# A change to a kernel

A Trainium2 kernel in raw Bass for eight cores. Each change is traced through the code before it is run; then its result is given, and at the end why.

## The inputs

From the reference program:

~~~python
kernel_name = 'mk_sandwich_d1_jaxref_r8_811da1'
~~~

The reference program's inputs, by name, type and shape, before any split over the cores:

~~~text
L0_attn_x: float32 [4, 1024, 128]
L0_attn_w_attn: float32 [384, 128]
L0_attn_b_attn: float32 [384]
L0_attn_w_proj: float32 [128, 128]
L0_attn_b_proj: float32 [128]
L0_attn_w_assign: float32 [64, 128]
L0_ffn_ln1_g: float32 [128]
L0_ffn_ln1_b: float32 [128]
L0_ffn_w_qkv: float32 [128, 384]
L0_ffn_b_qkv: float32 [384]
L0_ffn_w_o: float32 [128, 128]
L0_ffn_b_o: float32 [128]
L0_ffn_ln2_g: float32 [128]
L0_ffn_ln2_b: float32 [128]
L0_ffn_gate_w: float32 [128, 8]
L0_ffn_gate_b: float32 [8]
L0_ffn_W1: float32 [8, 128, 512]
L0_ffn_b1: float32 [8, 512]
L0_ffn_W2: float32 [8, 512, 128]
L0_ffn_b2: float32 [8, 128]
~~~

## The kernel

This version passes the check below. Parts that the changes do not touch are left out, as marked.

~~~python
import struct
from typing import Callable
from dataclasses import dataclass
import concourse.bass as bass
from concourse import mybir
from contextlib import ExitStack
P = 128
B, T, C = 4, 1024, 128
CORES = 8
OWN = B * T // CORES
H, D = 16, 8
HG, J = 4, 4
NT, NOWN = T // P, OWN // P
NCL, GS = 64, 32
# ... lines 15 to 20 left out
PARTS = 3
PAIRS = [(1, 3), (1, 2), (1, 1), (2, 1), (3, 1), (2, 2)]
ROWS = len(PAIRS) * D
KROWS = ROWS + PARTS
MASKS = 64
MAX0, MAX1 = MASKS + ROWS, MASKS + KROWS
NOCT = P // NTPC
# ... lines 28 to 45 left out
class Chain:
    def __init__(self, eng, sem, n=0):
        self.eng, self.sem, self.n = eng, sem, n
    def __call__(self, ins):
        self.n += 1
        ins.then_inc(self.sem, 1)
        self.eng.wait_ge(self.sem, self.n)
class Buffers:
    pass
def program(nc, A, out):
    ctx = ExitStack()
    v = Buffers()
    with ctx:
        def sb(name, shape, dt=fp32):
            return ctx.enter_context(nc.sbuf_tensor(name, shape, dt))
        v.sem = lambda name: ctx.enter_context(nc.semaphore(name))
# ... lines 62 to 66 left out
        v.ps = ctx.enter_context(nc.psum_tensor("ps", [P, 8, 512], fp32))
        v.ident, v.identb = sb("ident", [P, P]), sb("identb", [P, P], bf16)
        v.X = sb("X", [P, NT, C])
        v.XN = sb("XN", [P, NT, C])
        v.Z = sb("Z", [P, NOWN, C])
        v.hT = sb("hT", [P, T])
        v.Qst = sb("Qst", [P, 2, HG, J, 512], bf16)
        v.Kst = sb("Kst", [P, HG, J, TK], bf16)
        v.K2 = v.Qst[:, 0, :, :, :].rearrange("p g j n -> p g (j n)").rearrange("p g (j n) -> p g j n", j=2)
        v.Q2 = sb("Q2", [P, HG, 2 * OWN], bf16)
        v.Vst = sb("Vst", [P, NT, H, HW])
        v.Vcl = sb("Vcl", [P, H // 2, 2 * HW])
        work = sb("work", [P, 2 * (T + TK) + PARTS * (T + TK) // 2])
        place = [0]
        def carve(n):
            place[0] += n
            return work[:, place[0] - n:place[0]]
        v.QF, v.QR, v.KF, v.KR = (carve(w) for w in (T, T, TK, TK))
        v.Qp = carve(PARTS * T // 2).bitcast(bf16).rearrange("p (a n) -> p a n", a=PARTS)
        v.Kp = carve(PARTS * TK // 2).bitcast(bf16).rearrange("p (a n) -> p a n", a=PARTS)
        place[0] = 0
        v.ring = [carve(512) for _ in range(8)]
        v.Osb = [carve(512) for _ in range(2)]
        v.rec = carve(4 * J)
        v.hid = v.ring
        v.w1, v.w2 = sb("w1", [P, 3 * C]), sb("w2", [P, 3 * C])
        v.wp, v.wo = sb("wp", [P, C]), sb("wo", [P, C])
        v.bprow, v.borow = sb("bprow", [P, C]), sb("borow", [P, C])
# ... lines 95 to 97 left out
        v.QF2, v.QR2, v.KF2, v.KR2 = (sb(n, [P, 512]) for n in ("QF2", "QR2", "KF2", "KR2"))
        v.Qp2, v.Kp2 = (sb(n, [P, PARTS, 512], bf16) for n in ("Qp2", "Kp2"))
        v.b1T = sb("b1T", [P, E, FC])
        v.b2b = sb("b2b", [P, E, C])
        v.gw, v.gbrow, v.iota = sb("gw", [P, E]), sb("gbrow", [P, E]), sb("iota", [P, E])
        tabs = sb("tabs", [P, TABS])
        place[0] = 0
        def table(n):
            place[0] += n
            return tabs[:, place[0] - n:place[0]]
        v.tabs = tabs
        v.cols, v.qtab, v.ktab, v.ctab, v.ind = (table(n) for n in (8, GS, 2 * KSPAN, NCL, NOCT))
        (v.BQ1, v.BK1, v.BQ2, v.BK2, v.G1, v.B1, v.G2, v.B2) = range(8)
        v.bvrow = sb("bvrow", [P, 2, C])
        v.eps, v.eps2 = sb("eps", [P, 1]), sb("eps2", [P, 1])
        v.load_tables = lambda act: act.add_instruction(mybir.InstLoadActFuncSet(
            name=nc.get_next_instruction_name(), act_func_set_id=LN_AND_EXP, ins=[], outs=[]))
        v.stat, v.mv = sb("stat", [P, NT, 6]), sb("mv", [P, NT, 2])
        v.small, v.shift1 = sb("small", [P, 10, NT]), sb("shift1", [P, NT])
        v.lg, v.wt = sb("lg", [P, NT]), sb("wt", [P, NT])
        v.sm, v.wT, v.sm2 = sb("sm", [NT, P]), sb("wT", [NT, P]), sb("sm2", [NT, 2, E])
        v.fill = sb("fill", [P, 512], bf16)
        v.Aw, v.cxT = sb("Aw", [P, NCL]), sb("cxT", [P, P])
        v.Mneg, v.Mres = ([sb(f"{n}{i}", [P, J * 4]) for i in range(2)] for n in ("Mneg", "Mres"))
        v.Mhalf = sb("Mhalf", [P, 2, HG, J * 4])
        v.Mpart = [sb(f"Mpart{i}", [P, PARTS * J * 4], bf16) for i in range(2)]
        v.MT = [sb(f"MT{i}", [PARTS * J * 4, P], bf16) for i in range(2)]
        v.was = sb("was", [P, NT, C])
        v.Y = v.was
        v.GL, v.red = sb("GL", [P, 6, NOWN, E]), sb("red", [P, 7, NOWN])
        v.EW = sb("EW", [P, NOWN, E])
        v.late = v.sem("late_loaded")
        v.experts_in = v.sem("experts_loaded")
        v.mask_loaded, v.maxima_set = v.sem("masks_loaded"), v.sem("maxima_rows_loaded")
# ... lines 132 to 138 stand in the diff
        v.rows2_set = v.sem("stage2_maxima_rows_set")
        v.stacked2 = [[v.sem(f"stack2_{h}_{g}_loaded") for g in range(HG)] for h in range(2)]
        names = {n: v.sem(f"p2_{n}") for n in Prepare2.NAMES}
        first, second = (Prepare2(v, n, names) for n in range(2))
        stages = [prepare1(A, v), attend1(A, v, first), attend2(A, v, first, second), route(v), experts(v, out)]
        with nc.Block() as block:
            @block.sync
            def _(sp):
                for stage in stages:
                    stage.sync(sp)
            @block.scalar
            def _(act):
                for stage in stages:
                    stage.scalar(act)
            @block.gpsimd
            def _(pool):
                for stage in stages:
                    stage.gpsimd(pool)
            @block.vector
            def _(dve):
# ... lines 159 to 161 left out
            def _(pe):
# ... lines 163 to 175 left out
        last = dve.bn_stats(v.stat[:, t, :], src(t))
    chain(last)
    for t in range(n):
        last = dve.bn_aggr(v.mv[:, t, :], v.stat[:, t, :])
# ... lines 180 to 182 left out
def keep_busy(pe, v, i, n):
    for _ in range(n):
        pe.matmul(v.ps[:, i, :], v.fill[:, 0:P], v.fill[:, :], start=True, stop=True)
def sliding(ap, at, n, step, width):
    a = ap[:, at:at + width]
    return bass.AP(a.tensor, a.offset, [a.ap[0], [step, n], [1, width]])
def inverse_root(act, logged, n, log, out, variance, eps, scale=1.0):
    act.activation(log, variance, ACT.Ln, bias=eps[:, 0:1], scale=scale).then_inc(logged, 1)
    act.wait_ge(logged, n)
    return act.activation(out, log, ACT.Exp, scale=-0.5)
def prepare1(A, v):
    S = {n: v.sem(f"p1_{n}") for n in (
        "fill", "x0", "x1", "ident", "w1", "was", "tabs", "bv", "const", "chain", "aggr", "log", "root", "norm", "turned", "hT",
        "q_ps", "k_ps", "v_ps", "lg", "lgT", "shifted", "ex", "wT", "wback", "aw", "cx_ps", "cx", "ck",
        "qf", "kf", "qr", "kr", "kc", "values")}
    qm, km = A["c_qrows"].bitcast(bf16), A["c_krows"].bitcast(bf16)
    cols = lambda n: slice(n * 512, n * 512 + 512)
# ... lines 200 to 217 left out
    def store(eng, n):
        for a in range(PARTS):
            eng.wait_ge(ready["q", a], n + 1)
            store_part(eng, v.q1_dram[n], 0, a, v.Qp[:, a, cols(n)]).then_inc(v.q_stored[n], 16)
            eng.wait_ge(ready["k", a], n + 1)
            store_part(eng, v.k1_dram[n], 1, a, v.Kp[:, a, cols(n)]).then_inc(v.k_stored[n], 16)
    def copy_query_masks(act, g):
        first = 0 if g else 1
        act.activation(v.Qst[0:MASKS, 0, g, first:J], over(v.Qst[0:MASKS, 0, 0, 0, :], J - first), ACT.Copy)
    def copy_key_masks(act, g):
        first = 0 if g else 1
        act.activation(v.Kst[0:MASKS, g, first:J].bitcast(fp32), over(v.Kst[0:MASKS, 0, 0, :].bitcast(fp32), J - first),
                       ACT.Copy).then_inc(v.masked0, 1)
    def scalar(act):
        v.load_tables(act)
        for n in range(2):
            act.wait_ge(S["aggr"], n + 1)
            inverse_root(act, S["log"], n + 1, v.small[:, 0, n * 4:n * 4 + 4], v.small[:, 1, n * 4:n * 4 + 4],
                         v.mv[:, n * 4:n * 4 + 4, 1], v.eps).then_inc(S["root"], 1)
            act.wait_ge(S["turned"], n + 1)
            act.activation(v.hT[:, cols(n)], v.ps[:, n, :], ACT.Copy).then_inc(S["hT"], 1)
# ... lines 239 to 242 left out
        for n in range(2):
            act.wait_ge(S["qf"], n + 1)
            act.activation(v.Qp[:, 0, cols(n)], v.QF[:, cols(n)], ACT.Copy).then_inc(ready["q", 0], 1)
            act.wait_ge(S["kf"], n + 1)
            act.activation(v.Kp[:, 0, cols(n)], v.KF[:, cols(n)], ACT.Copy).then_inc(ready["k", 0], 1)
            if n == 0:
                act.wait_ge(S["shifted"], 1)
                act.activation(v.wT[:, :], v.sm[:, :], ACT.Exp).then_inc(S["ex"], 1)
                copy_key_masks(act, 0)
            else:
                act.wait_ge(S["cx_ps"], 1)
                act.activation(v.cxT[:, :].rearrange("p (a c) -> p a c", a=2), over(v.ps[:, 1, 0:NCL], 2), ACT.Copy)\
                   .then_inc(S["cx"], 1)
            act.wait_ge(S["qr"], n + 1)
            act.activation(v.Qp[:, 1, cols(n)], v.QR[:, cols(n)], ACT.Copy).then_inc(ready["q", 1], 1)
            act.wait_ge(S["kr"], n + 1)
            act.activation(v.Kp[:, 1, cols(n)], v.KR[:, cols(n)], ACT.Copy).then_inc(ready["k", 1], 1)
        for a in range(PARTS):
            act.wait_ge(v.kc_ready, a + 1)
            store_part(act, v.c1_dram, 1, a, v.Kp[:, a, T:TK]).then_inc(v.c_stored, 16)
        copy_query_masks(act, 1)
        copy_key_masks(act, 1)
        store(act, 1)
# ... lines 266 to 275 stand in the diff
        chain(pool.memset(v.Vcl[:, :, :], 0.0))
        chain(pool.memset(v.Vst[:, :, :, D:D + 1], 1.0))
        chain(pool.memset(v.Vcl[0:64, :, D:D + 1], 1.0))
        chain(pool.memset(v.Vcl[64:P, :, HW + D:HW + D + 1], 1.0))
        pool.wait_ge(S["values"], 1)
    def vector(dve):
        chain = Chain(dve, S["chain"])
        dve.memset(v.fill[:, :], 1.0).then_inc(S["fill"], 1)
        dve.memset(v.eps[:, :], EPS)
        dve.memset(v.eps2[:, :], EPS * EPS)
        for n in range(2):
            half = range(n * 4, n * 4 + 4)
            dve.wait_ge(S[f"x{n}"], 16)
            for t in half:
                last = dve.bn_stats(v.stat[:, t, :], v.X[:, t, :])
            chain(last)
            for t in half:
                last = dve.bn_aggr(v.mv[:, t, :], v.stat[:, t, :])
            last.then_inc(S["aggr"], 1)
            dve.wait_ge(S["root"], n + 1)
            for t in half:
                dve.tensor_scalar(v.XN[:, t, :], v.X[:, t, :], v.mv[:, t, 0:1], v.small[:, 1, t:t + 1],
                                  ALU.subtract, ALU.mult).then_inc(S["norm"], 1)
        dve.wait_ge(S["was"], 16)
        dve.wait_ge(S["norm"], NT)
        chain(dve.tensor_tensor(v.was[:, :, :], v.was[:, :, :], v.XN[:, :, :], ALU.mult))
        dve.tensor_reduce(v.lg[:, :], v.was[:, :, :], AX.X, ALU.add).then_inc(S["lg"], 1)
        def value_q(n):
            dve.wait_ge(S["q_ps"], n + 1)
            dve.scalar_tensor_tensor(grouped(v.QF[:, cols(n)]), grouped(v.ps[:, 2 + n, :]), v.cols[:, v.BQ1:v.BQ1 + 1],
                                     over(v.qtab, NG // 2), ALU.add, ALU.mult).then_inc(S["qf"], 1)
        def value_k(n):
            dve.wait_ge(S["k_ps"], n + 1)
            dve.scalar_tensor_tensor(grouped(v.KF[:, cols(n)]), grouped(v.ps[:, 4 + n, :]), v.cols[:, v.BK1:v.BK1 + 1],
                                     sliding(v.ktab, n * KSPAN, NG // 2, NCPG, GS), ALU.add, ALU.mult).then_inc(S["kf"], 1)
        def rest_q(n):
            dve.wait_ge(ready["q", 0], n + 1)
            dve.wait_ge(S["qf"], n + 1)
            dve.tensor_tensor(v.QR[:, cols(n)], v.QF[:, cols(n)], v.Qp[:, 0, cols(n)], ALU.subtract).then_inc(S["qr"], 1)
        def rest_k(n):
            dve.wait_ge(ready["k", 0], n + 1)
            dve.wait_ge(S["kf"], n + 1)
            dve.tensor_tensor(v.KR[:, cols(n)], v.KF[:, cols(n)], v.Kp[:, 0, cols(n)], ALU.subtract).then_inc(S["kr"], 1)
        def last_q(n):
            dve.wait_ge(ready["q", 1], n + 1)
            dve.wait_ge(S["qr"], n + 1)
            dve.tensor_tensor(v.Qp[:, 2, cols(n)], v.QR[:, cols(n)], v.Qp[:, 1, cols(n)], ALU.subtract)\
               .then_inc(ready["q", 2], 1)
        def last_k(n):
            dve.wait_ge(ready["k", 1], n + 1)
            dve.wait_ge(S["kr"], n + 1)
# ... lines 327 to 339 left out
        chain(dve.tensor_reduce(v.sm2[:, 1, :], wT, AX.X, ALU.add))
# ... lines 341 to 353 left out
        chain(dve.scalar_tensor_tensor(KC, v.ps[:, 4, 0:NCL], v.cols[:, v.BK1:v.BK1 + 1], v.ctab, ALU.add, ALU.mult))
# ... lines 355 to 368 left out
        dve.tensor_tensor(v.Vst[:, :, :, 0:D], bank(v, 6).rearrange("p (t h d) -> p t h d", t=NT, h=H),
                          over(v.bvrow[:, 0, :].rearrange("p (h d) -> p h d", h=H), NT), ALU.add)
        for i in range(2):
            rows = slice(64 * i, 64 * i + 64)
            pairs = lambda ap: ap.rearrange("p (k i d) -> p k i d", i=2, d=D)[:, :, i, :]
            last = dve.tensor_tensor(v.Vcl[rows, :, HW * i:HW * i + D], pairs(v.ps[rows, 4, P:2 * P]),
                                     pairs(v.bvrow[rows, 0, :]), ALU.add)
        last.then_inc(S["values"], 1)
    def tensor(pe):
# ... lines 378 to 380 left out
        for n in range(2):
            for t in range(n * 4, n * 4 + 4):
                pe.wait_ge(S["norm"], t + 1)
                last = pe.transpose(v.ps[:, n, t % 4 * C:t % 4 * C + C], v.XN[:, t, :], v.ident[:, :])
# ... lines 385 to 389 left out
            pe.wait_ge(S["hT"], n + 1)
            pe.matmul(v.ps[:, 2 + n, :], v.w1[:, 0:C], v.hT[:, cols(n)], start=True, stop=True).then_inc(S["q_ps"], 1)
            pe.matmul(v.ps[:, 4 + n, :], v.w1[:, C:2 * C], v.hT[:, cols(n)], start=True, stop=True).then_inc(S["k_ps"], 1)
        for t in range(NT):
            last = pe.matmul(v.ps[:, 6 + t // 4, t % 4 * C:t % 4 * C + C], v.hT[:, t * P:t * P + P],
                             v.w1[:, 2 * C:3 * C], start=True, stop=True)
        last.then_inc(S["v_ps"], 1)
        pe.wait_ge(S["wT"], 1)
        pe.transpose(v.ps[:, 0, 2 * P:2 * P + NT], v.sm[:, :], v.ident[0:NT, 0:NT]).then_inc(S["wback"], 1)
        pe.wait_ge(S["aw"], 1)
        for t in range(NT):
            at = t * NOCT
            last = pe.matmul(v.ps[:, 1, at:at + NOCT], v.XN[:, t, :], v.Aw[:, at:at + NOCT], start=True, stop=True)
        last.then_inc(S["cx_ps"], 1)
        pe.wait_ge(S["kf"], 1)
        pe.wait_ge(S["cx"], 1)
        pe.matmul(v.ps[:, 4, 0:NCL], v.w1[:, C:2 * C], v.cxT[:, 0:NCL], start=True, stop=True)
        pe.matmul(v.ps[:, 4, P:2 * P], v.cxT[:, :], v.w1[:, 2 * C:3 * C], start=True, stop=True).then_inc(S["ck"], 1)
        pe.wait_ge(S["qf"], 2)
        keep_busy(pe, v, 3, 36)
    return Stage(sync, scalar, gpsimd, vector, tensor)
STACKED = slice(MASKS, MASKS + ROWS)
STACKED_MAXIMA = [slice(64 * i + ROWS, 64 * i + KROWS) for i in range(2)]
def head_rows(dram, gs):
# ... lines 414 to 423 stand in the diff
def store_part(eng, dram, side, a, src):
    at = [i for i, pair in enumerate(PAIRS) if pair[side] == a + 1]
    step = at[1] - at[0] if len(at) > 1 else 1
    return eng.dma_start(dram[:, at[0]:at[-1] + 1:step, :], over(src, len(at)))
def late_loads(A, v):
    return [(v.bvrow[:, 1, :], A["b_v2"].partition_broadcast(P)), (v.w2[:, :], A["w_qkv2"]),
            (v.wp[:, :], A["w_proj"]), (v.wo[:, :], A["w_o"]),
            (v.bprow[:, :], A["b_proj"].partition_broadcast(P)), (v.borow[:, :], A["b_o"].partition_broadcast(P)),
            (v.gw[:, :], A["gate_w"]),
            (v.gbrow[:, :], A["gate_b"].partition_broadcast(P)), (v.iota[:, :], A["c_iota"]),
            (v.b1T[:, :, :], A["b1T"]), (v.b2b[:, :, :].rearrange("p e c -> p (e c)"), A["b2"].partition_broadcast(P))]
def expert_loads(A, v):
    return [(v.W1[:, :, :], A["W1"].rearrange("e p f -> p e f")),
            (v.W2[:, :, :, :].rearrange("p e f c -> p (e f) c"), A["W2"].rearrange("e (f p) c -> p (e f) c", p=P))]
def attend1(A, v, prepare):
    S = {n: v.sem(f"a1_{n}") for n in (
        "s1_full", "s1_free", "chain", "split", "turn", "mt", "rows0", "rows1", "s2_full", "exp", "av", "osb",
        "over", "normed")}
    UNITS = 2 * HG
    QU = T // 2
    TILES = QU // P
    M = J * TILES
    PIECES = TILES
    CHUNKS = 2 + TILES
    START = PIECES + 4
    TURN_AFTER, LAST_TURN_AFTER = 2, 1
    CLUSTERS = 2
    OVER_AFTER = 1
    LAG = 3
# ... lines 453 to 459 stand in the diff
        pieces = 0
        def look_ahead(want, c=0):
            nonlocal pieces
            while pieces < min(want, UNITS * PIECES):
                steps.append(("piece", pieces // PIECES, pieces % PIECES))
                pieces += 1
                if pieces == PIECES:
                    steps.append(("turn", 0, 0))
                elif pieces % PIECES == TURN_AFTER and pieces > 2 * PIECES:
                    steps.append(("turn", pieces // PIECES - 1, 0))
                if pieces == UNITS * PIECES:
                    due.append((c + LAST_TURN_AFTER, "turn", UNITS - 1, 0))
        def values(n):
            for w in waiting[:n]:
                steps.append(("av", *w))
                if w[1] == CHUNKS - 1:
                    steps.append(("copy", w[0], 0))
# ... lines 477 to 479 left out
        for c in range(UNITS * CHUNKS):
# ... lines 481 to 489 left out
            if c in PREPARE_AT:
                steps.append(("prepare", 0, PREPARE_AT[c]))
        values(len(waiting))
        steps.extend(event[1:] for event in sorted(due))
        return steps
    STEPS = order()
    late = late_loads(A, v)
    v.n_late = 16 * len(late)
    v.attended1, v.n_attended1 = S["normed"], [HG, UNITS]
    v.pieces1, v.n_pieces1 = S["s1_free"], [ONE_SLOT, UNITS * PIECES]
    slot = lambda n: v.ps[:, n % 2 * 2:n % 2 * 2 + 2, :] if n < ONE_SLOT else v.ps[:, 0:2, :]
    def free_slot(pe, n):
        if n >= 2:
            pe.wait_ge(S["s1_free"], n - 1 if n <= ONE_SLOT else n)
        return slot(n)
    def sync(sp):
        sp.wait_ge(v.q_stored[0], 16 * PARTS)
        load_queries(sp, v, 0, slice(0, 1))
        sp.wait_ge(v.k_stored[0], 16 * PARTS)
# ... lines 509 to 515 stand in the diff
            g, h = place(u)
# ... lines 517 to 522 stand in the diff
                for rows in STACKED_MAXIMA:
                    sp.dma_start(v.Q2[rows].rearrange("p g n -> p (g n)"), A["c_zeros"].bitcast(bf16)[:, 0:2 * OWN * HG])\
                        .then_inc(v.rows2_set, 16)
        for s in range(SLOTS):
            sp.wait_ge(S[f"rows{s}"], 16 * (UNITS // SLOTS))
        sp.wait_ge(v.attended1, HG)
        for rows in STACKED_MAXIMA:
            sp.dma_start(v.Qst[rows, 0].rearrange("p g j n -> p (g j n)"), A["c_ones"].bitcast(bf16)[:, 0:H * 512])\
                .then_inc(v.rows2_set, 16)
        prepare.sync(sp)
    def spare_bank(pe, turned, overs):
        for sem, n in (("mt", turned), ("normed", overs)):
            if n:
                pe.wait_ge(S[sem], n)
    def tensor(pe):
        n1 = n2 = turned = overs = 0
        preparing = prepare.tensor(pe)
        for kind, u, k in STEPS:
            g, h = place(u)
            if kind == "prepare":
                next(preparing)
                continue
# ... lines 545 to 551 stand in the diff
                        pe.wait_ge(v.masked0, u + 1)
                    else:
                        pe.wait_ge(v.masked, 16)
                banks = free_slot(pe, n1)
                q0, k0 = k * P, h * 512 + k * P
                for j in range(J):
                    at = j % 2 * (P + NCL)
                    pe.matmul(banks[:, j // 2, at:at + P], Q[:, j, q0:q0 + P], K[:, j, k0:k0 + P],
                              start=True, stop=True)
                    last = pe.matmul(banks[:, j // 2, at + P:at + P + NCL], Q[:, j, q0:q0 + P],
                                     K[:, j, T:TK], start=True, stop=True)
                last.then_inc(S["s1_full"], 1)
                n1 += 1
            elif kind == "turn":
                pe.wait_ge(S["split"], u + 1)
                spare_bank(pe, turned, overs)
                pe.transpose(v.ps[0:PARTS * M, 7, 0:P // 2].bitcast(bf16), v.Mpart[u % SLOTS][:, 0:PARTS * M],
                             v.identb[:, :])\
# ... lines 570 to 611 left out
    def vector(dve):
        chain = Chain(dve, S["chain"])
        n1 = 0
        preparing = prepare.vector(dve)
        for kind, u, k in STEPS:
# ... lines 617 to 620 left out
            if kind == "piece":
# ... lines 622 to 629 left out
                if k == PIECES - 1:
                    m, r = v.Mneg[s][:, 0:M], v.Mres[s][:, 0:M]
                    part = [v.Mpart[s][:, a * M:a * M + M] for a in range(PARTS)]
# ... lines 633 to 637 left out
            elif kind == "turn":
# ... lines 639 to 641 left out
                dve.tensor_copy(v.MT[s][0:PARTS * M, :], v.ps[0:PARTS * M, 7, 0:P // 2].bitcast(bf16))\
                   .then_inc(S["mt"], 1)
            elif kind == "over":
                g, h = place(u)
# ... lines 646 to 652 left out
    def scalar(act):
        n = 0
        preparing = prepare.scalar(act)
        for kind, u, k in STEPS:
# ... lines 657 to 665 left out
            elif kind == "copy":
# ... lines 667 to 669 left out
                act.activation(v.Osb[u % 2][:, 0:QU], v.ps[:, 6, 0:QU], ACT.Copy).then_inc(S["osb"], 1)
    return Stage(sync, scalar, prepare.gpsimd, vector, tensor)
def attend2(A, v, first, prepare):
    S = {n: v.sem(f"a2_{n}") for n in (
        "slot_full", "slot_free", "chain", "chain_pool", "joined", "split", "rows0", "rows1", "s2_full", "exp", "av", "osb")}
    cuts = [(128, 128, 128, 128)] + [(256, 256)] * (HG - 2) + [(256, 128, 128)]
    spans = [(g, sum(cuts[g][:i]), cuts[g][i]) for g in range(HG) for i in range(len(cuts[g]))]
    UNITS = len(spans)
    tiles = lambda u: spans[u][2] // P
    keys = lambda u: 512 // spans[u][2]
    by_head = lambda g: max(cuts[g]) == P
    def halves_of(u):
        g, q0, nq = spans[u]
        return v.Mhalf[:, :, g, q0 // P * 4:(q0 + nq) // P * 4]
    def stack(u):
        g, q0, nq = spans[u]
        if by_head(g):
            return v.Q2[:, g].rearrange("p (j n) -> p j n", j=2)[:, :, q0:q0 + nq]
        return v.Q2[:, g, 2 * q0:2 * q0 + 2 * nq].rearrange("p (j n) -> p j n", j=2)
# ... lines 689 to 696 stand in the diff
    RING, BANKS = len(v.ring), 3
    SLOTS = 2
    def order():
        steps, waiting, due = [], [], []
        pieces = [(u, k) for u in range(UNITS) for k in range(0, pieces_of(u), 2)][:EARLY]
        pieces += [(u, k) for u in range(UNITS) for k in range(pieces_of(u)) if (u, k) not in pieces]
        ready = [pieces.index((u, pieces_of(u) - 1)) + 1 for u in range(UNITS)]
        fills = [(u, k) for u in range(UNITS) for k in range(steps_of(u))]
        done = 0
        start = [sum(steps_of(w) for w in range(u)) for u in range(UNITS)]
        want = [max(ready[u] for u in range(UNITS) if max(0, start[u] - LEAD) <= c)
                for c in range(len(fills))]
        for c in reversed(range(len(fills) - 1)):
            want[c] = max(want[c], want[c + 1] - 1 - (c < 16 and c % 2))
        def look_ahead(want):
            nonlocal done
            while done < min(want, len(pieces)):
                u, k = pieces[done]
                for part in PREPARE_AT.get(done, ()):
# ... lines 716 to 725 left out
        for c, (u, k) in enumerate(fills):
# ... lines 727 to 743 left out
            for at, w in list(overs):
                if at <= c:
                    overs.remove((at, w))
                    steps.append(("over", w, 0))
        steps.extend(("over", w, 0) for at, w in overs)
# ... lines 749 to 751 left out
    turned, normed = ([slots.index((kind, u)) + 1 for u in range(UNITS)] for kind in ("turn", "over"))
    heavy = expert_loads(A, v)
    v.attended2, v.n_attended2 = S["slot_free"], len(slots)
    def sync(sp):
        halves = [(i, slice(64 * i, 64 * i + ROWS)) for i in range(2)]
        def queries(g):
            for i, rows in halves:
                src = head_rows(v.q2_dram, slice(g, g + 1))[:, i::2, :]
                if by_head(g):
                    sp.dma_start(v.Q2[rows, g].rearrange("p (j n) -> p j n", j=2), src).then_inc(v.stacked2[0][g], 16)
                else:
                    for u in range(UNITS):
# ... lines 764 to 766 left out
        def keys_of(g, h):
            for i, rows in halves:
                sp.dma_start(v.K2[:, g][rows, :, h * 512:h * 512 + 512], head_rows(v.k2_dram[h], slice(g, g + 1))[:, i::2, :])\
                    .then_inc(v.stacked2[h][g], 16)
        sp.wait_ge(v.stored_q2, 16 * PARTS)
        sp.wait_ge(v.stored_k2[0], 16 * PARTS)
        for g in range(HG):
# ... lines 774 to 776 left out
        sp.wait_ge(v.stored_k2[1], 16 * PARTS)
        for g in range(HG):
# ... lines 779 to 781 left out
        for u in range(UNITS):
            g, q0, nq = spans[u]
            R = PARTS * 2 * tiles(u)
# ... lines 785 to 796 left out
    def tensor(pe):
# ... lines 798 to 803 left out
        for kind, u, k in STEPS:
# ... lines 805 to 809 left out
            if kind == "piece":
# ... lines 811 to 818 left out
                for i in range(2):
                    rows = slice(64 * i, 64 * i + KROWS)
# ... lines 821 to 824 left out
            elif kind == "turn":
                R = PARTS * 4 * tiles(u)
# ... lines 827 to 831 left out
            elif kind == "fill":
# ... lines 833 to 839 left out
                for a in range(keys(u)):
                    for i in range(2):
                        rows = slice(64 * i, 64 * i + KROWS)
# ... lines 843 to 866 left out
    def vector(dve):
        chain = Chain(dve, S["chain"])
        n1 = 0
        preparing = prepare.vector(dve)
        for kind, u, k in STEPS:
# ... lines 872 to 891 left out
            elif kind == "turn":
                R = PARTS * 4 * tiles(u)
# ... lines 894 to 910 left out
    def gpsimd(pool):
        prepare.gpsimd(pool)
        chain = Chain(pool, S["chain_pool"])
        for u in range(UNITS):
            s, M = u % SLOTS, 4 * tiles(u)
            m, r = (x[s][:, 0:M].rearrange("p (i n) -> p i n", i=2) for x in (v.Mneg, v.Mres))
            by_part = v.Mpart[s][:, 0:PARTS * M].rearrange("p (i a n) -> p i a n", i=2, a=PARTS)
            part = [by_part[:, :, a, :] for a in range(PARTS)]
# ... lines 919 to 925 left out
    def scalar(act):
        n = groups = 0
        preparing = prepare.scalar(act)
        for kind, u, k in STEPS:
# ... lines 930 to 933 left out
                for i in range(2):
                    if n >= RING:
                        act.wait_ge(S["av"], (n - RING) // 4 + 1)
                    act.activation(v.ring[n % RING][:, :], v.ps[:, 4 + n % BANKS, :], ACT.Exp, scale=SCALE)\
                       .then_inc(S["exp"], 1)
                    n += 1
            elif kind == "av":
                groups += 1
            elif kind == "copy":
                nq = spans[u][2]
                act.wait_ge(S["av"], groups)
                if u >= 2:
                    act.wait_ge(S["slot_free"], normed[u - 2])
                act.activation(v.Osb[u % 2][:, 0:nq], v.ps[:, 7, 0:nq], ACT.Copy).then_inc(S["osb"], 1)
    return Stage(sync, scalar, gpsimd, vector, tensor)
def project(pe, v, t, w):
    return pe.matmul(v.ps[:, t, 0:C], v.hT[:, t * P:t * P + P], w[:, :], start=True, stop=True)
# ... lines 951 to 957 stand in the diff
        self.tiles = range(n * 4, n * 4 + 4)
        self.cols = slice(n * 512, n * 512 + 512)
        self.at, self.y_at, self.q_at, self.k_at, self.v_at = ((2, 3, 3, 2, 3), (4, 5, 5, 6, 7))[n]
        self.small = lambda k: v.small[:, k, n * 4:n * 4 + 4]
        self.col = lambda k: v.cols[:, k:k + 1]
    def wait(self, eng, name, n):
        eng.wait_ge(self.S[name], n + self.n * self.PER_HALF.get(name, 1))
    def tensor(self, pe):
        v, S, n, tiles = self.v, self.S, self.n, self.tiles
        tile_at = lambda b, t: v.ps[:, b, t % 4 * C:t % 4 * C + C]
        pe.wait_ge(v.late, v.n_late)
        pe.wait_ge(v.attended1, v.n_attended1[n])
        pe.wait_ge(v.pieces1, v.n_pieces1[n])
        for t in tiles:
            last = pe.transpose(tile_at(self.at, t), v.XN[:, t, :], v.ident[:, :])
        last.then_inc(S["att_turned"], 1)
# ... lines 974 to 981 stand in the diff
        for t in tiles:
            self.wait(pe, "norm", t % 4 + 1)
            last = pe.transpose(tile_at(self.at, t), v.XN[:, t, :], v.ident[:, :])
        last.then_inc(S["turned"], 1)
        yield
        self.wait(pe, "hT", 1)
        if n == 0:
            pe.matmul(v.ps[:, self.q_at, :], v.w2[:, 0:C], v.hT[:, self.cols], start=True, stop=True).then_inc(S["q_ps"], 1)
        pe.matmul(v.ps[:, self.k_at, :], v.w2[:, C:2 * C], v.hT[:, self.cols], start=True, stop=True).then_inc(S["k_ps"], 1)
# ... lines 991 to 996 stand in the diff
        yield
        yield
    def scalar(self, act):
        v, S, n = self.v, self.S, self.n
        self.wait(act, "att_turned", 1)
        act.activation(v.hT[:, self.cols], v.ps[:, self.at, :], ACT.Copy).then_inc(S["att"], 1)
        yield
        yield
        variance = v.mv[:, n * 4:n * 4 + 4, 1]
        self.wait(act, "aggr", 1)
        inverse_root(act, S["log"], 1 + 3 * n, self.small(0), self.small(1), variance, v.eps).then_inc(S["root"], 1)
        yield
        self.wait(act, "aggr", 2)
        act.activation(self.small(4), variance, ACT.Ln, bias=v.eps[:, 0:1]).then_inc(S["log"], 1)
        act.activation(self.small(5), variance, ACT.Ln, bias=v.eps2[:, 0:1], scale=1.0 + EPS).then_inc(S["log"], 1)
        self.wait(act, "log", 3)
        act.activation(v.small[:, 2:4, n * 4:n * 4 + 4], v.small[:, 4:6, n * 4:n * 4 + 4], ACT.Exp, scale=-0.5).then_inc(S["root"], 1)
        yield
        self.wait(act, "turned", 1)
# ... lines 1016 to 1030 stand in the diff
        chain = Chain(dve, S["chain"], n * self.PER_HALF["chain"])
        rstd, rz, rr = (self.small(k) for k in (1, 2, 3))
        mean = lambda t: v.mv[:, t, 0:1]
        def spreads():
            for t in tiles:
                last = dve.bn_aggr(v.mv[:, t, :], v.stat[:, t, :])
# ... lines 1037 to 1044 stand in the diff
                dve.bn_stats(v.stat[:, t - 1, :], v.Y[:, t - 1, :])
        self.wait(dve, "y", 4)
        chain(dve.bn_stats(v.stat[:, tiles[-1], :], v.Y[:, tiles[-1], :]))
        spreads()
        yield
        self.wait(dve, "root", 1)
        for t in tiles:
            last = dve.scalar_tensor_tensor(v.X[:, t, :], v.Y[:, t, :], rstd[:, t % 4:t % 4 + 1], v.X[:, t, :], ALU.mult, ALU.add)
        chain(last)
        if n == 0:
            self.wait(dve, "aggr", 1)
            dve.tensor_tensor(v.shift1[:, 0:NOWN], v.mv[:, 0:NOWN, 0], rstd, ALU.mult).then_inc(S["z"], 1)
        for t in tiles:
            last = dve.bn_stats(v.stat[:, t, :], v.X[:, t, :])
        chain(last)
        if n == 0:
            self.wait(dve, "z", 1)
        spreads()
        yield
        self.wait(dve, "root", 2)
        for t in tiles:
            dve.tensor_scalar(v.XN[:, t, :], v.X[:, t, :], mean(t), rr[:, t % 4:t % 4 + 1], ALU.subtract, ALU.mult)\
               .then_inc(S["norm"], 1)
        yield
# ... lines 1069 to 1071 left out
        yield
        if n == 0:
            self.wait(dve, "q_ps", 1)
            dve.tensor_scalar(v.QF2[:, :], v.ps[:, self.q_at, :], self.col(v.BQ2), None, ALU.add).then_inc(S["qf"], 1)
        self.wait(dve, "k_ps", 1)
        dve.tensor_scalar(v.KF2[:, :], v.ps[:, self.k_at, :], self.col(v.BK2), None, ALU.add).then_inc(S["kf"], 1)
        yield
        if n == 0:
            self.wait(dve, "q1", 1)
            self.wait(dve, "qf", 1)
            dve.tensor_tensor(v.QR2[:, :], v.QF2[:, :], v.Qp2[:, 0, :], ALU.subtract).then_inc(S["qr"], 1)
        self.wait(dve, "k1", 1)
        self.wait(dve, "kf", 1)
        dve.tensor_tensor(v.KR2[:, :], v.KF2[:, :], v.Kp2[:, 0, :], ALU.subtract).then_inc(S["kr"], 1)
        self.wait(dve, "v_ps", 1)
        dve.tensor_tensor(v.Vst[:, tiles[0]:tiles[-1] + 1, :, 0:D], v.ps[:, self.v_at, :].rearrange("p (t h d) -> p t h d", t=4, h=H),
                          over(v.bvrow[:, 1, :].rearrange("p (h d) -> p h d", h=H), 4), ALU.add).then_inc(S["values"], 1)
        yield
        if n == 0:
            self.wait(dve, "q2", 1)
            self.wait(dve, "qr", 1)
            dve.tensor_tensor(v.Qp2[:, 2, :], v.QR2[:, :], v.Qp2[:, 1, :], ALU.subtract).then_inc(S["q3"], 1)
        self.wait(dve, "k2", 1)
        self.wait(dve, "kr", 1)
        dve.tensor_tensor(v.Kp2[:, 2, :], v.KR2[:, :], v.Kp2[:, 1, :], ALU.subtract).then_inc(S["k3"], 1)
        yield
    def gpsimd(self, pool):
        v, S = self.v, self.S
        if self.n == 0:
            self.wait(pool, "z", 1 + NOWN)
            pool.wait_ge(v.late, v.n_late)
            pool.tensor_tensor(v.Z[:, :, :], v.Z[:, :, :], over(v.borow[:, :], NOWN), ALU.add)
    def sync(self, sp):
        v, S, n = self.v, self.S, self.n
        for a in range(PARTS):
            if n == 0:
                self.wait(sp, f"q{a + 1}", 1)
                store_part(sp, v.q2_dram, 0, a, v.Qp2[:, a, :]).then_inc(v.stored_q2, 16)
            self.wait(sp, f"k{a + 1}", 1)
            store_part(sp, v.k2_dram[n], 1, a, v.Kp2[:, a, :]).then_inc(v.stored_k2[n], 16)
def route(v):
    S = {n: v.sem(f"r_{n}") for n in (
        "att_turned", "att", "y_ps", "chain", "aggr", "log", "root", "norm", "turned", "hT", "added")}
    log, rstd = v.small[:, 0, 0:NOWN], v.small[:, 1, 0:NOWN]
    col = lambda k: v.cols[:, k:k + 1]
    v.routed = S["hT"]
    def tensor(pe):
        pe.wait_ge(v.attended2, v.n_attended2)
        for t in range(NOWN):
            last = pe.transpose(v.ps[:, 4, t * C:t * C + C], v.XN[:, t, :], v.ident[:, :])
        last.then_inc(S["att_turned"], 1)
        pe.wait_ge(S["att"], 1)
        for t in range(NOWN):
            project(pe, v, t, v.wo).then_inc(S["y_ps"], 1)
        for t in range(NOWN):
            pe.wait_ge(S["norm"], t + 1)
            last = pe.transpose(v.ps[:, 5, t * C:t * C + C], v.XN[:, t, :], v.ident[:, :])
        last.then_inc(S["turned"], 1)
    def scalar(act):
        act.wait_ge(S["att_turned"], 1)
        act.activation(v.hT[:, 0:OWN], v.ps[:, 4, :], ACT.Copy).then_inc(S["att"], 1)
        act.wait_ge(S["aggr"], 1)
        inverse_root(act, S["log"], 1, log, rstd, v.mv[:, 0:NOWN, 1], v.eps).then_inc(S["root"], 1)
        act.wait_ge(S["turned"], 1)
        act.activation(v.hT[:, 0:OWN], v.ps[:, 5, :], ACT.Identity, bias=col(v.B2), scale=col(v.G2))\
           .then_inc(S["hT"], 1)
    def vector(dve):
        chain = Chain(dve, S["chain"])
        for t in range(NOWN):
            dve.wait_ge(S["y_ps"], t + 1)
            dve.tensor_tensor(v.Z[:, t, :], v.Z[:, t, :], v.ps[:, t, 0:C], ALU.add).then_inc(S["added"], 1)
# ... lines 1143 to 1149 left out
        last.then_inc(S["aggr"], 1)
        dve.wait_ge(S["root"], 1)
        for t in range(NOWN):
            dve.tensor_scalar(v.XN[:, t, :], v.Z[:, t, :], v.mv[:, t, 0:1], rstd[:, t:t + 1],
                              ALU.subtract, ALU.mult).then_inc(S["norm"], 1)
    return Stage(nothing, scalar, nothing, vector, tensor)
def experts(v, out):
    S = {n: v.sem(f"e_{n}") for n in (
        "lg_ps", "chain", "delta", "ex", "hid_ps", "relu", "out_ps", "out_tile", "added", "tile", "aggr", "log", "root", "fin",
        "stored")}
    log, rstd = v.small[:, 0, 0:NOWN], v.small[:, 1, 0:NOWN]
    def out_bank(e, t):
        return 4 + e % 2 if e < E - 1 else (5, 6, 7, 4)[t]
    def tensor(pe):
        pe.wait_ge(v.experts_in, 32)
        pe.wait_ge(v.routed, 1)
        def hidden(e):
            for f in range(FC):
                if e:
                    pe.wait_ge(S["relu"], (e - 1) * FC + f + 1)
                pe.matmul(v.ps[:, f, :], v.W1[:, e, f * P:f * P + P], v.hT[:, 0:OWN], start=True, stop=True)\
                  .then_inc(S["hid_ps"], 1)
        hidden(0)
        for t in range(NOWN):
            last = pe.matmul(v.ps[:, 6, t * E:t * E + E], v.hT[:, t * P:t * P + P], v.gw[:, :],
                             start=True, stop=True)
        last.then_inc(S["lg_ps"], 1)
        for e in range(E):
# ... lines 1178 to 1184 left out
            for t in range(NOWN):
                if e == E - 1 and t == NOWN - 1:
                    pe.wait_ge(S["added"], E - 1)
                for f in range(FC):
                    last = pe.matmul(v.ps[:, out_bank(e, t), t * C:t * C + C],
# ... lines 1190 to 1193 left out
    def scalar(act):
        for e in range(E):
# ... lines 1196 to 1200 left out
            for f in range(FC):
                act.wait_ge(S["hid_ps"], e * FC + f + 1)
                act.activation(v.hid[e % 2 * FC + f][:, :], v.ps[:, f, :], ACT.Relu, bias=v.b1T[:, e, f:f + 1])\
                   .then_inc(S["relu"], 1)
        for t in range(NOWN):
            act.wait_ge(S["aggr"], t + 1)
            inverse_root(act, S["log"], t + 1, log[:, t:t + 1], rstd[:, t:t + 1], v.mv[:, t, 1:2], v.eps).then_inc(S["root"], 1)
    def vector(dve):
        chain = Chain(dve, S["chain"])
        def finish(t):
            dve.wait_ge(S["root"], t + 1)
            chain(dve.tensor_scalar(v.Z[:, t, :], v.Z[:, t, :], v.mv[:, t, 0:1], rstd[:, t:t + 1],
                                    ALU.subtract, ALU.mult))
            dve.scalar_tensor_tensor(v.Z[:, t, :], v.X[:, t, :], v.shift1[:, t:t + 1], v.Z[:, t, :],
                                     ALU.subtract, ALU.add).then_inc(S["fin"], 1)
# ... lines 1216 to 1219 left out
        chain(dve.tensor_tensor(L, v.ps[:, 6, 0:NOWN * E].rearrange("p (t e) -> p t e", t=NOWN),
                                over(v.gbrow[:, :], NOWN), ALU.add))
        chain(dve.tensor_reduce(m1, L, AX.X, ALU.max))
        chain(dve.tensor_tensor(hit1, L, over(m1, E, 2), ALU.is_equal))
        chain(dve.scalar_tensor_tensor(first1, hit1, -float(E), iota, ALU.mult, ALU.add))
        chain(dve.tensor_reduce(i1, first1, AX.X, ALU.min))
        chain(dve.tensor_tensor(hit1, first1, over(i1, E, 2), ALU.is_equal))
        chain(dve.scalar_tensor_tensor(L2, hit1, -3.0e38, L, ALU.mult, ALU.add))
# ... lines 1228 to 1230 left out
        chain(dve.scalar_tensor_tensor(first2, hit2, -float(E), iota, ALU.mult, ALU.add))
# ... lines 1232 to 1234 left out
        chain(dve.tensor_scalar(den, ex, 1.0, None, ALU.add))
        chain(dve.reciprocal(m1, den))
        chain(dve.tensor_tensor(first2, hit2, over(ex, E, 2), ALU.mult))
        chain(dve.tensor_tensor(first1, first2, hit1, ALU.add))
        chain(dve.tensor_tensor(v.EW[:, :, :], first1, over(m1, E, 2), ALU.mult))
        def add_b2(e):
            for t in range(NOWN):
                last = dve.scalar_tensor_tensor(v.Z[:, t, :], v.b2b[:, e, :], v.EW[:, t, e:e + 1], v.Z[:, t, :],
                                                ALU.mult, ALU.add)
            chain(last)
        add_b2(0)
        for e in range(E):
            if e + 1 < E:
                add_b2(e + 1)
            for t in range(NOWN):
# ... lines 1250 to 1253 left out
                last = dve.scalar_tensor_tensor(v.Z[:, t, :], v.ps[:, out_bank(e, t), t * C:t * C + C],
                                                v.EW[:, t, e:e + 1], v.Z[:, t, :], ALU.mult, ALU.add)
                if e == E - 1:
# ... lines 1257 to 1259 left out
                    dve.bn_aggr(v.mv[:, t, :], v.stat[:, t, :]).then_inc(S["aggr"], 1)
# ... lines 1261 to 1272 left out
def constants(half):
    import numpy as np
    f = np.float32
    div = np.exp(np.arange(0, D, 2, dtype=f) * f(-np.log(10000.0) / D)).astype(f)
# ... lines 1277 to 1284 left out
    group, place = t // GS, t % GS
    g, r = np.arange(NG)[:, None], np.arange(GS)[:, None]
    qmask = np.concatenate([group[None] == g, place[None] == r]).astype(f)
    allowed = np.concatenate([np.concatenate([group[None] == g, c[None] < g * NCPG], 1),
                              np.concatenate([place[None] <= r, np.ones((GS, NCL), bool)], 1)])
    kmask = np.where(allowed, f(0), f(NEG))
    upper = lambda a: np.ascontiguousarray((np.ascontiguousarray(a, f).view(np.uint32) >> 16).astype(np.uint16))
    return {
# ... lines 1293 to 1299 left out
        "c_zeros": upper(np.zeros((PARTS, 2 * H * 512))),
        "c_ones": upper(np.ones((PARTS, H * TK))),
    }
def kernel(**inputs):
# ... lines 1304 to 1309 left out
    shared = {
        "w_qkv1": a["L0_attn_w_attn"].T, "w_qkv2": ffn("w_qkv"),
        "w_proj": a["L0_attn_w_proj"].T, "b_proj": a["L0_attn_b_proj"], "w_o": ffn("w_o"), "b_o": ffn("b_o"),
        "b_v1": ba[2 * C:3 * C], "b_v2": bq[2 * C:3 * C], "gate_w": ffn("gate_w"), "gate_b": ffn("gate_b"),
        "W1": ffn("W1"), "W2": ffn("W2"), "b1T": ffn("b1").reshape(E, FC, P).transpose(2, 0, 1),
        "b2": ffn("b2").reshape(E * C),
    }
    cols = np.stack([ba[0:C], ba[C:2 * C], bq[0:C], bq[C:2 * C], ffn("ln1_g"), ffn("ln1_b"), ffn("ln2_g"),
                     ffn("ln2_b")], axis=1)
    maps = []
    for core in range(CORES):
# ... lines 1321 to 1330 left out
    out = nc.dram_tensor("out_dram", (OWN, C), fp32, kind="ExternalOutput").ap()
    program(nc, A, out)
    r = run(nc, maps, core_ids=list(range(CORES)))
    return np.concatenate([r.results[core]["out_dram"] for core in range(CORES)]).reshape(B, T, C)
~~~

## The check

Each version is built for the chip and then run in the instruction-level simulator with its race detector on. The run must end, and the outputs must be finite and agree with the reference within bounds. A version can fail by a data race, a semaphore race, a deadlock, NaN or inf, wrong values, a read of memory that it has not written, or a refusal by the build. The simulator fills memory that was never written with NaN and refuses most reads of bytes that still belong to an earlier tile.

## Change 1, to the kernel above

~~~diff
--- before.py
+++ after.py
@@ -132,7 +132,7 @@
         v.masked0, v.masked = v.sem("first_masks_copied"), v.sem("masks_copied")
         v.q_stored, v.k_stored = ([v.sem(f"{n}_parts_half{h}_stored") for h in range(2)] for n in "qk")
         v.c_stored, v.c_loaded = v.sem("cluster_parts_stored"), v.sem("cluster_parts_loaded")
-        v.stacked1 = [[v.sem(f"stack1_{h}_{g}_loaded") for g in range(HG if h == 0 else 1)] for h in range(2)]
+        v.stacked1 = [v.sem(f"stack1_{g}_loaded") for g in range(HG)]
         v.parts_ready = {(n, a): v.sem(f"{n}_part{a}_ready") for n in "qk" for a in range(PARTS)}
         v.kc_ready = v.sem("cluster_parts_ready")
         v.stored_q2, v.stored_k2 = v.sem("query_parts2_stored"), [v.sem(f"key_parts2_half{h}_stored") for h in range(2)]
@@ -266,10 +266,6 @@
         for g in (2, 3):
             copy_query_masks(act, g)
             copy_key_masks(act, g)
-        act.wait_ge(v.q_stored[1], 16 * PARTS)
-        load_queries(act, v, 1, slice(0, HG))
-        act.wait_ge(v.k_stored[1], 16 * PARTS)
-        load_keys(act, v, 1, slice(0, HG))
     def gpsimd(pool):
         chain = Chain(pool, S["const"])
         chain(pool.memset(v.Vst[:, :, :, D:HW], 0.0))
@@ -414,10 +410,10 @@
     return dram[gs.start * J * D:gs.stop * J * D].rearrange("(j d) i n -> (d i) j n", d=D)
 def load_queries(eng, v, h, gs):
     eng.dma_start(v.Qst[STACKED, h, gs].rearrange("p g j n -> p (g j) n"), head_rows(v.q1_dram[h], gs))\
-        .then_inc(v.stacked1[h][gs.start], 16)
+        .then_inc(v.stacked1[gs.start], 16)
 def load_keys(eng, v, h, gs):
     eng.dma_start(v.Kst[STACKED, gs, :, h * 512:h * 512 + 512].rearrange("p g j n -> p (g j) n"), head_rows(v.k1_dram[h], gs))\
-        .then_inc(v.stacked1[h][gs.start], 16)
+        .then_inc(v.stacked1[gs.start], 16)
 def load_clusters(eng, v):
     eng.dma_start(v.Kst[STACKED, :, :, T:TK].rearrange("p g j n -> p (g j) n"), head_rows(v.c1_dram, slice(0, HG)))\
         .then_inc(v.c_loaded, 16)
@@ -453,7 +449,8 @@
     RING = len(v.ring)
     SLOTS = 2
     place = lambda u: (u % HG, u // HG)
-    PREPARE_AT = {29: 0, 31: 1, 34: 2, 37: 3, 40: 4, 42: 5, 44: 6, 46: 7}
+    AHEAD = 3
+    PREPARE_AT = {29: 0, 33: 1, 35: 2, 38: 3, 40: 4, 42: 5, 44: 6, 46: 7}
     ONE_SLOT = 28
     def order():
         steps, waiting, due = [], [], []
@@ -509,7 +506,7 @@
         load_keys(sp, v, 0, slice(0, 1))
         sp.wait_ge(v.c_stored, 16 * PARTS)
         load_clusters(sp, v)
-        for g in range(1, HG):
+        for g in range(1, AHEAD):
             load_queries(sp, v, 0, slice(g, g + 1))
             load_keys(sp, v, 0, slice(g, g + 1))
         for u in range(UNITS):
@@ -517,6 +514,12 @@
             sp.wait_ge(S["mt"], u + 1)
             sp.dma_start(v.Qst[MAX0:MAX1, h, g].rearrange("p j (t q) -> p (j t) q", q=P),
                          v.MT[u % SLOTS][0:PARTS * M, :]).then_inc(S[f"rows{u % SLOTS}"], 16)
+            if u + AHEAD < UNITS:
+                g, h = place(u + AHEAD)
+                sp.wait_ge(v.q_stored[h], 16 * PARTS)
+                load_queries(sp, v, h, slice(g, g + 1))
+                sp.wait_ge(v.k_stored[h], 16 * PARTS)
+                load_keys(sp, v, h, slice(g, g + 1))
             if u == 3:
                 for dst, src in late:
                     sp.dma_start(dst, src).then_inc(v.late, 16)
@@ -545,7 +548,7 @@
             Q, K = v.Qst[0:MAX1, h, g], v.Kst[0:MAX1, g]
             if kind == "piece":
                 if k == 0:
-                    pe.wait_ge(v.stacked1[h][0 if h else g], 32)
+                    pe.wait_ge(v.stacked1[g], 32 * (h + 1))
                     pe.wait_ge(v.c_loaded, 16)
                     pe.wait_ge(v.maxima_set, 32)
                     if h == 0:
@@ -689,8 +692,8 @@
     loads_of = lambda g: 16 * 2 * (1 + (1 if by_head(g) else len(cuts[g])))
     steps_of = lambda u: NT // keys(u) * 2
     pieces_of = lambda u: tiles(u) * 2 * 2
-    EARLY = 14
-    PREPARE_AT = {0: (0, 1), 1: (2,), 2: (3,), 3: (4,), 4: (5,), 5: (6,), 7: (7,)}
+    EARLY = 10
+    PREPARE_AT = {0: (0, 1), 1: (2,), 2: (3,), 3: (4,), 4: (5,), 5: (6,), 6: (7,)}
     LEAD, TURN_LEAD = 6, 3
     TURN_AFTER, OVER_AFTER = 3, 1
     LAG, GROUP = 2, 2
@@ -951,7 +954,7 @@
 class Prepare2:
     NAMES = ("att_turned", "att", "y_ps", "y", "chain", "aggr", "log", "root", "norm", "turned", "hT", "q_ps", "k_ps", "v_ps",
              "qf", "kf", "q1", "k1", "qr", "kr", "q2", "k2", "q3", "k3", "z", "values")
-    PER_HALF = {"y": 4, "chain": 3, "aggr": 2, "log": 3, "root": 2, "norm": 4}
+    PER_HALF = {"y": 4, "y_ps": 4, "chain": 3, "aggr": 2, "log": 3, "root": 2, "norm": 4}
     def __init__(self, v, n, S):
         self.v, self.n, self.S = v, n, S
         self.done, self.n_done = S["values"], n + 1
@@ -974,8 +977,7 @@
         yield
         self.wait(pe, "att", 1)
         for t in tiles:
-            last = pe.matmul(tile_at(self.y_at, t), v.hT[:, t * P:t * P + P], v.wp[:, :], start=True, stop=True)
-        last.then_inc(S["y_ps"], 1)
+            pe.matmul(tile_at(self.y_at, t), v.hT[:, t * P:t * P + P], v.wp[:, :], start=True, stop=True).then_inc(S["y_ps"], 1)
         yield
         yield
         yield
@@ -991,6 +993,7 @@
         yield
         if n == 0:
             self.wait(pe, "qf", 1)
+            self.wait(pe, "q1", 1)
         for t in tiles:
             last = pe.matmul(tile_at(self.v_at, t), v.hT[:, t * P:t * P + P], v.w2[:, 2 * C:3 * C], start=True, stop=True)
         last.then_inc(S["v_ps"], 1)
@@ -1016,15 +1019,20 @@
         act.activation(v.hT[:, self.cols], v.ps[:, self.at, :], ACT.Identity, bias=self.col(v.B1), scale=self.col(v.G1))\
            .then_inc(S["hT"], 1)
         yield
-        for a, rest, whole in ((0, v.QF2, v.KF2), (1, v.QR2, v.KR2)):
-            if n == 0:
-                self.wait(act, "qr" if a else "qf", 1)
-                act.activation(v.Qp2[:, a, :], rest[:, :], ACT.Copy).then_inc(S[f"q{a + 1}"], 1)
-            self.wait(act, "kr" if a else "kf", 1)
-            if n:
-                act.wait_ge(v.stored_k2[0], 16 * PARTS)
-            act.activation(v.Kp2[:, a, :], whole[:, :], ACT.Copy).then_inc(S[f"k{a + 1}"], 1)
-            yield
+        if n == 0:
+            self.wait(act, "q_ps", 1)
+            act.activation(v.Qp2[:, 0, :], v.ps[:, self.q_at, :], ACT.Identity, bias=self.col(v.BQ2)).then_inc(S["q1"], 1)
+        self.wait(act, "k_ps", 1)
+        if n:
+            act.wait_ge(v.stored_k2[0], 16 * PARTS)
+        act.activation(v.Kp2[:, 0, :], v.ps[:, self.k_at, :], ACT.Identity, bias=self.col(v.BK2)).then_inc(S["k1"], 1)
+        yield
+        if n == 0:
+            self.wait(act, "qr", 1)
+            act.activation(v.Qp2[:, 1, :], v.QR2[:, :], ACT.Copy).then_inc(S["q2"], 1)
+        self.wait(act, "kr", 1)
+        act.activation(v.Kp2[:, 1, :], v.KR2[:, :], ACT.Copy).then_inc(S["k2"], 1)
+        yield
         yield
     def vector(self, dve):
         v, S, n, tiles = self.v, self.S, self.n, self.tiles
@@ -1037,8 +1045,8 @@
             last.then_inc(S["aggr"], 1)
         yield
         dve.wait_ge(v.late, v.n_late)
-        self.wait(dve, "y_ps", 1)
         for t in tiles:
+            self.wait(dve, "y_ps", t % 4 + 1)
             dve.tensor_tensor(v.Y[:, t, :], v.ps[:, self.y_at, t % 4 * C:t % 4 * C + C], v.bprow[:, :], ALU.add).then_inc(S["y"], 1)
             if t % 4:
                 self.wait(dve, "y", t % 4)
~~~

### Trace

1. Hunks in order.
 - `v.stacked1`: from a list per half and group to one semaphore per group, `stack1_{g}_loaded`.
 - `prepare1.scalar`: drops the ACT waits on `v.q_stored[1]`, `v.k_stored[1]` and the two half-1 loads.
 - `load_queries`, `load_keys`: increment `v.stacked1[gs.start]`.
 - `attend1`: `AHEAD = 3`; prepare parts 1 to 3 move to 33, 35, 38. `sync` loads groups 1 and 2 first, then unit `u + 3` inside the unit loop.
 - PE piece wait: `v.stacked1[g]` at `32 * (h + 1)`.
 - `attend2`: `EARLY` 14 to 10; part 7 moves from 7 to 6.
 - `Prepare2`: `y_ps` counts 4 per half, one increment per matmul, and DVE waits tile by tile (banks 3 and 5).
 - `Prepare2.tensor`: adds a wait on `q1` before the value matmuls.
 - `Prepare2.scalar`: ACT makes `Qp2[:, 0]` and `Kp2[:, 0]` from PSUM banks `q_at`, `k_at` (3 and 2; `k_at` 6 for n = 1).

2. Counts of `stacked1`. Group g gets 16 + 16 for half 0 and 16 + 16 for half 1, so 32, then 64. Can half-1 increments satisfy the wait for 32? Group 0, half 1 is unit 4, loaded at u = 1 after `sp.wait_ge(S["mt"], u + 1)` with 2. Turn 1 is placed by `pieces % PIECES == TURN_AFTER` at pieces = 10, after PE passed the group 0 wait for 32 at piece 0. For group 3, unit 7 is loaded at u = 4 after mt 5, whose turn sits at 22 pieces, past piece 12. The wait for 32 always precedes those increments. Closed.

3. Deadlock in the new loads? Unit 3 (piece 12) needs mt 1, from turn 0 at 4 pieces. Unit 4 (piece 16) needs mt 2, at 10 pieces. Unit 7 (piece 28) needs mt 5, at 22. SP also waits on `q_stored[1]`, which comes from `store(act, 1)` in `prepare1`, a part of ACT's stream with no dependence on `attend1`. The last load is at u = 4, since 4 + 3 < 8 and 5 + 3 is not. Closed. Destinations `Qst[STACKED, 1, g]` and `Kst[STACKED, g, :, 512:1024]` do not meet the half-0 pieces, which read columns 0 to 511 and `T:TK`.

4. What did the removed ACT waits protect? `work` is carved twice. With TK = T + NCL = 1088: QF 0..1024, QR ..2048, KF ..3136, KR ..4224, Qp 4224..5760 in fp32 columns. On the second pass the ring is 0..4096, `Osb[0]` 4096..4608, `Osb[1]` 4608..5120, `rec` 5120..5136. `Qp[:, 0, cols(1)]` is 4480..4736, so it overlaps `Osb[0]` in 4480..4608. The half-1 store DMA reads it: `store_part(eng, v.q1_dram[n], 0, a, v.Qp[:, a, cols(n)]).then_inc(v.q_stored[n], 16)`, issued by ACT.

5. Does anything still order `act.activation(v.Osb[u % 2][:, 0:QU], ...)` for u = 0 after that DMA? Formerly ACT itself waited on `q_stored[1]`. Now only SP does, at u = 1, after it has issued the maxima rows of unit 1. Its later signals are `stacked1[0]` at 64 (piece 16) and the rows of unit 2 (rows0 at 32). The unit 0 copy follows the unit's sixth chunk, with `LAG = 3` about chunk 8; unit 2's chunks begin at 12. The `look_ahead` calls are left out. `START` = 8, and `ONE_SLOT = 28` next to prepare at 29 suits about two pieces per three chunks, giving about 13 pieces at chunk 8, short of piece 16. An open read-against-write race is likely, but it is not certain without those lines.

6. `y_ps` counts: PE adds 1 per tile, four per half, and `wait` adds `n * 4`. DVE asks for 1..4, then 5..8. The numbers agree. `y` and the other entries are unchanged.

7. What about the bank under that wait? `tile_at(self.y_at, t)` is `v.ps[:, b, t % 4 * C:...]`; for n = 0 all four tiles lie in bank 3 over 128 partitions, for n = 1 in bank 5. PE issues tile 0, increments `y_ps` to 1, and goes straight to tile 1 in columns 128..255 of bank 3. DVE, released by `self.wait(dve, "y_ps", t % 4 + 1)` at 1, reads `v.ps[:, 3, 0:128]` in its `tensor_tensor`. Does PE wait for that read? Between the four matmuls there is no wait; the only one before them is on `att`. Before the change, DVE waited for the single increment after the last matmul, so no overlap existed. The Trainium skill's PSUM page says that a TensorE write and a VectorE read in one bank and quadrant at the same time collide even at disjoint columns, and that guarding must be by bank. This does not close: tile 1's write and tile 0's read are unordered. By contrast, `route` uses `project`, whose output is `v.ps[:, t, 0:C]`, one bank per tile.

8. ACT's new reads. `q_ps` releases ACT: `act.activation(v.Qp2[:, 0, :], v.ps[:, self.q_at, :], ...)`. The same semaphore releases DVE: `dve.tensor_scalar(v.QF2[:, :], v.ps[:, self.q_at, :], ...)`. Both read bank 3 on every partition with no order between them. The PSUM page counts reads against reads as a collision as well. The same holds for `k_ps`, banks 2 and 6. In the old code ACT read `QF2` and `KF2` in SBUF after `qf` and `kf`. This is a second kind of bank conflict.

9. The new PE wait on `q1` before values: for n = 0, v_at = q_at = 3, so PE must follow both readers; `qf` covers DVE and `q1` covers ACT. ACT increments `q1` in its part 5 and PE waits in part 6, so there is no cycle. Closed. For n = 1, values go to bank 7, apart from k's bank 6.

10. ACT's two last copies: `QR2` after `qr` and `KR2` after `kr`. `Kp2[:, 0]` for n = 1 follows `stored_k2[0]` at 48, and its later parts follow in ACT order. DVE still waits on `q1` and `qf` before `QR2`. The yields stay two plus one, so the parts remain aligned. Operands are legal: ScalarE may read PSUM and writes bf16 to SBUF here, with a per-partition bias already in `v.cols`. Values agree up to rounding, as `QR2` subtracts the rounded part actually stored.

11. Schedule numbers: `EARLY` 10 and part 7 at piece 6 keep all eight parts in ascending order; 29, 33, 35, 38, 40 do the same in `attend1`. The ordering lines around them are partly left out, and nothing printed contradicts the new numbers.

12. Weighing. Semaphore counts and progress hold. The earliest fault in program order is the unordered `Osb[0]` write over `Qp` half 1 while its store may still be reading, likely but dependent on unprinted order lines. The printed lines alone establish the bank 3 conflict between the PE projection and DVE's tile reads, then the ACT and DVE reads of the q and k banks. All are unordered accesses to one memory, so a data race report is the forecast.

Verdict before the run: it fails with a data race (chance of passing: 6 in 100).

### Result

The version failed with a data race.

~~~text
RaceCondition: Single-core race (core 0)
WRITE(work) without proper synchronization with prior op READ(work) that updates q_parts_half1_stored to 16, but this WRITE only waited on q_parts_half1_stored >= 0. The prior op is SDMA packets on HWDGE queue of Activation (qActDynamicHW) engines 0,1,2,3,4,5,6,7,8,9,10,11,12,13,14,15 (#4 on engine 0).
Prior Instruction I-287 : ACT DMACopy wait:S[q_part0_ready]>=2 out=[dt.bfloat16@q_parts1_set+393216:[[3072, 128], [512, 3], [1, 512]]] in=[dt.bfloat16@work_set+8960:[[14784, 128], [0, 3], [1, 512]]] queue=qActDynamicHW mode=Copy oob_is_err=True cce_op=AluOpType.bypass single_packet=False ant_dge_precooked=True  update:S[q_parts_half1_stored]+=16
Current Instruction I-319 : ACT Activation wait:S[a1_av]>=6 out=[dt.float32@work_set+4096:[[7392, 128], [1, 512]]] in=[dt.float32@ps_set+3072:[[4096, 128], [1, 512]], 0, 1, 0] func=ActivationFunctionType.Copy  update:S[a1_osb]++1
~~~

## Trying a fix

Steps 4 and 5 found this fault: I-287 reads `work` from fp32 column 4480, and I-319 writes `Osb[0]` from 4096 with no wait on `q_parts_half1_stored`. ACT must itself wait for 48 before its first `Osb` copy; SP keeps the moved loads.

~~~diff
--- before.py
+++ after.py
@@ -671,4 +671,6 @@
                 if u >= 2:
                     act.wait_ge(S["over"], u - 1)
+                if u == 0:
+                    act.wait_ge(v.q_stored[1], 16 * PARTS)
                 act.activation(v.Osb[u % 2][:, 0:QU], v.ps[:, 6, 0:QU], ACT.Copy).then_inc(S["osb"], 1)
     return Stage(sync, scalar, prepare.gpsimd, vector, tensor)
~~~

The count 48 covers all three stores, so `Osb[0]`, `Osb[1]` and, likely through `osb`, DVE's `rec` follow their reads. ACT issued those stores earlier, so no cycle arises; the ring stays below column 4224, clear of `Qp`. The bank sharing of steps 7 and 8 remains a chip hazard and is the main risk: a detector that judges by bank would report it, one that judges by overlapping bytes would not. Chance of passing: 77 in 100.

The patched version failed with a data race.

~~~text
PsumBankConflict: PSUM bank conflict (core 0): DVE READ(ps) and the earlier PE WRITE(ps) both use PSUM bank 3, partitions 0-31, and nothing orders them: the earlier instruction is PE instruction #578 and engine DVE is only synchronized with PE instructions through #575. Two engines may not access one 2048-byte PSUM bank within the same 32-partition quadrant at the same time, reads included and whether or not their bytes overlap (here partitions 0-127 on PE and 0-127 on DVE): the bank is one single-ported RAM per partition and the hardware does not arbitrate. On trn2 the NEFF runs to completion and NRT reports TRAINIUM_NC_ERROR_TYPE_PSUM_COLLISION (NRT_EXEC_COMPLETED_WITH_ERR, code 1004), a colliding read can return corrupted data and a colliding Activation or DVE write is mostly dropped; measured for every pairing of a PE write, an Activation read or write and a DVE read or write in one block, clean across quadrants and across banks. Order the two with a semaphore wait, or put them on different banks. (neuron-cc's scheduler fences such pairs, in a pass concourse does not run; Tile se
~~~

### A second try, on top of the first

The first try's fault is gone; another that it hid now shows. The message, cut at its end, reports a DVE read of bank 3 with an earlier PE write, #578, while DVE is ordered only through #575. Three instructions apart fits step 7: `y_ps` at 1 releases DVE while PE still projects tiles 1 to 3 into columns 128 to 511 of the bank. The per-tile wait set it off. All four tiles share a bank, so DVE must await count 4 of its half; PE's increments can stay. Step 8 names the same slip: `q_ps` and `k_ps` each release ACT and DVE together onto banks 3, 2 and 6. Letting DVE also wait for `q1` and `k1` orders those reads and keeps ACT's early read from PSUM.

~~~diff
--- before.py
+++ after.py
@@ -1048,6 +1048,6 @@
         yield
         dve.wait_ge(v.late, v.n_late)
+        self.wait(dve, "y_ps", 4)
         for t in tiles:
-            self.wait(dve, "y_ps", t % 4 + 1)
             dve.tensor_tensor(v.Y[:, t, :], v.ps[:, self.y_at, t % 4 * C:t % 4 * C + C], v.bprow[:, :], ALU.add).then_inc(S["y"], 1)
             if t % 4:
@@ -1083,6 +1083,8 @@
         if n == 0:
             self.wait(dve, "q_ps", 1)
+            self.wait(dve, "q1", 1)
             dve.tensor_scalar(v.QF2[:, :], v.ps[:, self.q_at, :], self.col(v.BQ2), None, ALU.add).then_inc(S["qf"], 1)
         self.wait(dve, "k_ps", 1)
+        self.wait(dve, "k1", 1)
         dve.tensor_scalar(v.KF2[:, :], v.ps[:, self.k_at, :], self.col(v.BK2), None, ALU.add).then_inc(S["kf"], 1)
         yield
~~~

Counts 4 and 8 follow the last projection of each half, and one engine at a time reads each q or k bank. ACT's part 5 needs no DVE result of that part; its wait on `stored_k2[0]` rests on half-0 stores, whose inputs are older, so no cycle shows. The later bank 3 write waits for `qf` and `q1`. What remains is a conflict or wait in left-out lines, such as the next users of banks 2 and 6. Chance of passing: 85 in 100.

The patched version passed the check.

The pass confirms the count-48 wait and the `y_ps` wait at 4; `q1` and `k1` were added without a run that showed their conflict alone (not run on a chip). The patch cures both faults shown. It gives up DVE's tile-by-tile start on the projection and the simultaneous q and k reads. For n = 1, DVE's `KF2` now also waits, through `k1`, for `stored_k2[0]`. That `rec` follows through `osb` rested on left-out lines.

## Why change 1 failed

Two rules decide the case. Where a buffer is carved a second time, an engine may overwrite the bytes that a DMA reads of its first use only after that DMA has completed; the code and message give this, and the Trainium skill's DMA page adds that only the full semaphore count shows completion. Before the change, ACT's own wait for all three query stores protected the ring's neighbours. On a chip nothing orders the pair either; whether the store is still reading by then is a matter of timing.

The second rule is the PSUM page's: two engines are kept apart by bank and quadrant, not by bytes. One increment after the last projection, and ACT's reading of `QF2` and `KF2` in SBUF, had kept to it.

The trace in hindsight. The forecast was right. Steps 4 and 5 decided the first run. Step 5's piece and chunk estimate rested on left-out lines and called the race likely but "not certain"; the message settles it.

Step 7 decided the second run, which came once the first fault was cured. Step 8 follows from the same bank rule, but no run showed its conflict by itself: the patched version mends it together with step 7's.

Step 10 is false at "its later parts follow in ACT order": `Kp2[:, 1]` is written by ACT, but `Kp2[:, 2]` is written by DVE after its wait on `k2`.

To carry over. When a change moves a DMA load to another queue, list the waits removed with it, and check whether one of them also kept the old engine from overwriting a DMA's source that a later carve of the same buffer reuses. When a change splits one PSUM increment into several, or lets a second engine read PSUM, check the order for each bank and quadrant.
